# Gated windowed cross-attention with rotary embedding, then a top-4 expert mixture

A Trainium2 kernel in raw Bass, and a series of changes to it. Each change is traced through the code, then its result is given.

The kernel runs 64 attention chunks (16 units of four heads) and then 72 expert passes, with every engine on its own queue and ordered only by counting semaphores. Over the steps of the attention loop the tensor queue computes scores, transposes probabilities and multiplies by values, while the vector queue finds minima and divides, and the scalar queue takes exponentials and copies or rounds out of PSUM. A shared list of jobs (`q`, `k`, `v`, `xT`, `y`, weight pieces and others) is walked in one order by all queues, and a buffer of the PSUM pair `ring` passes from each job that uses it to the ring job two places later through `released`. Operands of the projections are split into a rounded high part on the scalar queue and a rest on the vector or Pool queue, and three products are summed. The expert phase reuses `sneg`, `prob`, `ring` and the arena, again gated by semaphore counts.

## The inputs

The reference program's inputs, by name, type and shape:

~~~text
x: float32 [4, 512, 256]
ctx_1024: float32 [4, 512, 256]
g_xattn: float32 [1]
g_ffn: float32 [1]
L0_xattn_wq: float32 [1024, 256]
L0_xattn_wk: float32 [1024, 256]
L0_xattn_wv: float32 [1024, 256]
L0_xattn_wo: float32 [256, 1024]
L0_ffn_shared_up: float32 [2, 128, 256]
L0_ffn_shared_down: float32 [2, 256, 128]
L0_ffn_routed_up: float32 [16, 128, 256]
L0_ffn_routed_down: float32 [16, 256, 128]
L0_ffn_router_w: float32 [16, 256]
~~~

## The kernel

This version passes the check below.

~~~python
from contextlib import ExitStack
import numpy as np
from concourse import mybir
F32 = mybir.dt.float32
F32R = mybir.dt.float32r
ALU = mybir.AluOpType
ACT = mybir.ActivationFunctionType
AX_X = mybir.AxisListType.X
P = 128
B, L, D = 4, 512, 256
H, DH, W = 16, 64, 64
HALF = DH // 2
ROPE_BASE = 10000.0
KC = D // P
TT = L // P
G = 4
GD = G * DH
GROUPS = H // G
UNITS = B * GROUPS
CHUNKS = UNITS * G
NS, NR, TOPK = 2, 16, 4
NE = NS + NR
SENT = 8 - TOPK
EPS = 1e-5
SCALE = float(DH) ** -0.5
MASKED = -1e30
PIECE = KC * D
WPIECES = 4 * GROUPS
RAW = 4
def products(stationary, moving):
    (sh, sl), (mh, ml) = stationary, moving
    return ((sh, mh), (sh, ml), (sl, mh))
def build(nc, x_d, ctx_d, gx_d, gf_d, w_d, e_d, rw_d, cos_d, sin_d, mask_d, ident_d, out_d):
    with ExitStack() as ctx:
        def sb(name, shape, dt=F32):
            return ctx.enter_context(nc.sbuf_tensor(name, shape, dt))
        def sem(name):
            return ctx.enter_context(nc.semaphore(name))
        x = sb("x", [P, B, TT, D])
        wh = sb("wh", [P, NE, PIECE], F32R)
        wl = sb("wl", [P, NE, PIECE], F32R)
        raw = sb("raw", [P, RAW, PIECE])
        xTh = [sb(f"xTh{i}", [P, KC, L], F32R) for i in range(2)]
        xTl = [sb(f"xTl{i}", [P, KC, L], F32R) for i in range(2)]
        craw = sb("craw", [P, KC, L])
        cos = sb("cos", [P, L])
        sin = sb("sin", [P, 2, L])
        mask = sb("mask", [P, 2, P])
        ident = sb("ident", [P, P])
        xn = sb("xn", [P, TT, D])
        stats = sb("stats", [P, TT, 6])
        mv = sb("mv", [P, TT, 2])
        vare = sb("vare", [P, TT])
        rstd = sb("rstd", [P, TT])
        mhalf = sb("mhalf", [P, TT])
        gates_in = sb("gates_in", [P, 2])
        tg = sb("tg", [P, 2])
        rw = sb("rw", [P, KC, NR])
        rwh = sb("rwh", [P, KC, NR], F32R)
        rwl = sb("rwl", [P, KC, NR], F32R)
        sizes = dict(rot1=(2, 2, L), rot2=(2, 2, L), qT=(2, 2, L), kT=(2, 2, W + L),
                     v_al=(2, TT, GD), v_sh=(2, TT, GD))
        arena = sb("arena", [P, sum(int(np.prod(s)) for s in sizes.values())])
        cuts, at = {}, 0
        for name, (a, b, c) in sizes.items():
            cuts[name] = arena[:, at:at + a * b * c].rearrange("p (a b c) -> p a b c", a=a, b=b)
            at += a * b * c
        rot1, rot2 = cuts["rot1"], cuts["rot2"]
        qT, kT = cuts["qT"], cuts["kT"]
        v_al, v_sh = cuts["v_al"], cuts["v_sh"]
        gate_bc = arena[:, 0:NR * L].rearrange("p (e n) -> p e n", e=NR)
        sneg = sb("sneg", [P, 2, TT, P])
        prob = sb("prob", [P, 3, TT, P])
        pT = sb("pT", [P, 4, TT, P])
        nmax = sb("nmax", [P, 4, TT])
        rsum = sb("rsum", [P, 4, TT])
        rinv = sb("rinv", [P, 2, TT])
        oTh = sb("oTh", [P, 2, L], F32R)
        oTl = sb("oTl", [P, 2, L], F32R)
        act_g = sneg[:, :, :, :].rearrange("p a t c -> p a (t c)")
        act_f = prob[:, :, :, :].rearrange("p a t c -> p a (t c)")
        lmax = sb("lmax", [P, TT])
        lex = sb("lex", [P, TT, NR])
        lexp = sb("lexp", [P, TT, NR])
        lsum = sb("lsum", [P, TT])
        linv = sb("linv", [P, TT])
        pr = sb("pr", [P, TT, NR + SENT])
        top = sb("top", [P, TT, 8])
        rep = sb("rep", [P, TT, NR + SENT])
        gate = sb("gate", [P, TT, NR])
        gT = craw[0:NR, 0, :]
        gT_d = nc.dram_tensor("gate_scratch", (B, NR, L), F32).ap()
        ring = [ctx.enter_context(nc.psum_tensor(f"ring{i}", [P, 2, L], F32)) for i in range(2)]
        psS = [ctx.enter_context(nc.psum_tensor(f"psS{i}", [P, TT, P], F32)) for i in range(2)]
        psT = ctx.enter_context(nc.psum_tensor("psT", [P, TT, P], F32))
        psO = ctx.enter_context(nc.psum_tensor("psO", [P, L], F32))
        in_x = [sem(f"in_x{b}") for b in range(B)]
        in_ctx = sem("in_ctx")
        in_raw = [sem(f"in_raw{i}") for i in range(RAW)]
        in_ident, in_rope = sem("in_ident"), sem("in_rope")
        in_const = sem("in_const")
        pool_init = sem("pool_init")
        w_hi = sem("w_hi")
        w_lo_v = sem("w_lo_v")
        w_lo_p = sem("w_lo_p")
        rw_hi, rw_lo = sem("rw_hi"), sem("rw_lo")
        c_hi, c_lo = sem("c_hi"), sem("c_lo")
        tg_done = sem("tg_done")
        ln_stat = sem("ln_stat")
        ln_rstd = sem("ln_rstd")
        ln_norm = sem("ln_norm")
        xT_pe, xT_hi, xT_lo = sem("xT_pe"), sem("xT_hi"), sem("xT_lo")
        qk_pe = [sem("q_pe"), sem("k_pe")]
        qk_mul = [sem("q_mul"), sem("k_mul")]
        qk_add = [sem("q_add"), sem("k_add")]
        q_in = [sem(f"q_in{i}") for i in range(2)]
        k_in = [sem(f"k_in{i}") for i in range(2)]
        v_pe, v_out = sem("v_pe"), sem("v_out")
        v_in = [sem(f"v_in{i}") for i in range(2)]
        s_pe, s_max, s_exp = sem("s_pe"), sem("s_max"), sem("s_exp")
        s_inv, s_norm = sem("s_inv"), sem("s_norm")
        p_pe, p_out = sem("p_pe"), sem("p_out")
        oT_pe, oT_hi, oT_lo = sem("oT_pe"), sem("oT_hi"), sem("oT_lo")
        y_pe, y_out = sem("y_pe"), sem("y_out")
        dve_link, pool_link = sem("dve_link"), sem("pool_link")
        r_pe, r_sub, r_exp, r_gate = sem("r_pe"), sem("r_sub"), sem("r_exp"), sem("r_gate")
        gT_pe, gT_out, gT_dram = sem("gT_pe"), sem("gT_out"), sem("gT_dram")
        gate_in = [sem(f"gate_in{i}") for i in range(NR)]
        up_pe, f_gelu, f_mul = sem("up_pe"), sem("f_gelu"), sem("f_mul")
        f_hi, f_lo, down_pe = sem("f_hi"), sem("f_lo"), sem("down_pe")
        z_out, out_done = sem("z_out"), sem("out_done")
        def slot(i):
            return i if i < NE else i - NE
        def expert_piece(e):
            return WPIECES + e
        prologue = [("ctx", 0), ("w", 0), ("w", 1), ("stat", 0), ("norm", 0), ("k", 0), ("w", 2),
                    ("xT", 0), ("v", 0), ("q", 0), ("w", 3), ("w", 4), ("w", 5), ("k", 1), ("v", 1),
                    ("w", 6), ("w", 7)]
        steps = []
        for c in range(CHUNKS + 4):
            u, k = divmod(c, 4)
            b, g = divmod(u, GROUPS)
            jobs = []
            if k == 0 and u + 1 < UNITS:
                jobs.append(("q", u + 1))
            if k == 1 and 1 <= u and u + 1 < UNITS:
                jobs.append(("k", u + 1))
            if k == 1 and g == 2 and b + 1 < B:
                jobs.append(("xT", b + 1))
            if k == 2 and 1 <= u and u + 1 < UNITS:
                jobs.append(("v", u + 1))
            if k == 3 and u >= 1:
                jobs.append(("y", u - 1))
            if k == 3 and g == 2 and b + 1 < B:
                jobs.append(("ctx", b + 1))
            if u < 2 and k >= 2:
                jobs += [("w", 8 + 4 * u + 2 * (k - 2)), ("w", 9 + 4 * u + 2 * (k - 2))]
            if k == 3 and g == 1 and b + 1 < B:
                jobs.append(("stat", b + 1))
            if k == 0 and g == 2 and b + 1 < B:
                jobs.append(("norm", b + 1))
            jobs += {(UNITS - 3, 1): [("stat", B)], (UNITS - 3, 3): [("norm", B)],
                     (UNITS - 2, 1): [("xT", B)], (UNITS - 2, 2): [("r", 0)],
                     (UNITS - 1, 0): [("gT", 0)]}.get((u, k), [])
            if (u, k) == (UNITS - 4, 0):
                jobs += [("w", expert_piece(e)) for e in range(NS)]
            if k == 0 and u >= UNITS - 2:
                first = NS + 4 * (u - (UNITS - 2))
                jobs += [("w", expert_piece(e)) for e in range(first, first + 4)]
            steps.append((c, jobs))
        attended = {2 * p + 4: p for p in range(CHUNKS // 2)}
        experts = [(b, e) for b in range(B) for e in range(NE)]
        N = len(experts)
        after = {n: [] for n in range(N + 2)}
        after[0] += [("w", expert_piece(e)) for e in range(NE - 4, NE)]
        for b in range(B - 1):
            for e, kind in ((1, "stat"), (2, "norm"), (4, "xT"), (7, "r"), (10, "gT")):
                after[b * NE + e].append((kind, b + 1 + (B if kind in ("stat", "norm", "xT") else 0)))
        for b in range(B):
            after[b * NE + NE + 1].append(("z", b))
        in_ring = ("xT", "q", "k", "v", "y", "r", "gT")
        jobs_a = [j for jobs in [prologue] + [jobs for _, jobs in steps] for j in jobs]
        ring_jobs = [j for j in jobs_a if j[0] in in_ring]
        ring_at = {j: n for n, j in enumerate(ring_jobs)}
        def banks(job):
            if job in ring_at:
                r = ring[ring_at[job] % 2]
                return [r[:, 0, :], r[:, 1, :]]
            return [psT[:, :, :].rearrange("p t c -> p (t c)"),
                    psO[:, :]]
        def both_banks(job):
            return ring[ring_at[job] % 2]
        def released(job):
            kind, n = job
            return {"xT": (xT_lo, n + 1), "q": (qk_mul[0], n + 1), "k": (qk_mul[1], n + 1),
                    "v": (v_out, n + 1), "y": (y_out, n + 1),
                    "r": (r_sub, n + 1), "gT": (gT_out, n + 1)}[kind]
        def fillings(u):
            return u // 2 + 1
        def side(j):
            return 0 if j < B else (j - B) % 2
        def wait_w_lo(eng, i):
            if i < 3:
                eng.wait_ge(w_lo_v, i + 1)
            else:
                eng.wait_ge(w_lo_p, i - 2)
        def wait_slot_free(eng, i):
            if i >= NE:
                g, m = divmod(slot(i), 4)
                eng.wait_ge(y_pe if m == 3 else v_pe, (B - 1) * GROUPS + g + 1)
        consts = 16 * 4
        block = ctx.enter_context(nc.Block())
        @block.sync
        def _(sp):
            def load_piece(i):
                if i >= RAW:
                    sp.wait_ge(w_hi, i - RAW + 1)
                    wait_w_lo(sp, i - RAW)
                src = w_d[i] if i < WPIECES else e_d[i - WPIECES]
                sp.dma_start(raw[:, i % RAW, :], src).then_inc(in_raw[i % RAW], 16)
            def load_ctx(b):
                if b:
                    sp.wait_ge(c_lo, b)
                sp.dma_start(craw[:, :, :], ctx_d[b]).then_inc(in_ctx, 16)
            def lay_heads(u, is_k):
                sp.wait_ge(qk_add[is_k], u + 1)
                if u >= 2:
                    sp.wait_ge(s_pe, G * (u - 1))
                if is_k and u < 2:
                    sp.wait_ge(pool_init, 1)
                for h in range(G):
                    for half in range(2):
                        row = (h % 2) * DH + half * HALF
                        dst = (kT[row:row + HALF, u % 2, h // 2, W:W + L] if is_k
                               else qT[row:row + HALF, u % 2, h // 2, :])
                        sp.dma_start(dst, rot1[h * HALF:(h + 1) * HALF, int(is_k), half, :]
                                     ).then_inc((k_in if is_k else q_in)[u % 2], 16)
            def shift_values(u):
                sp.wait_ge(v_out, u + 1)
                sp.dma_start(v_sh[W:P, u % 2, :, :], v_al[0:W, u % 2, :, :]).then_inc(v_in[u % 2], 16)
                sp.dma_start(v_sh[0:W, u % 2, 1:TT, :],
                             v_al[W:P, u % 2, 0:TT - 1, :]).then_inc(v_in[u % 2], 16)
            def spread_gates(b):
                sp.wait_ge(gT_out, b + 1)
                sp.dma_start(gT_d[b], gT).then_inc(gT_dram, 16)
                sp.wait_ge(gT_dram, 16 * (b + 1))
                for r in range(NR):
                    if b:
                        sp.wait_ge(f_mul, (b - 1) * NR + r + 1)
                    elif r == 0:
                        sp.wait_ge(s_pe, CHUNKS)
                    sp.dma_start(gate_bc[:, r, :],
                                 gT_d[b, r].partition_broadcast(P)).then_inc(gate_in[r], 16)
            load_ctx(0)
            sp.dma_start(x[:, 0, :, :], x_d[0]).then_inc(in_x[0], 16)
            load_piece(0)
            sp.dma_start(ident[:, :], ident_d).then_inc(in_ident, 16)
            load_piece(1)
            load_piece(2)
            sp.dma_start(cos[:, :], cos_d).then_inc(in_rope, 16)
            sp.dma_start(sin[:, :, :], sin_d).then_inc(in_rope, 16)
            load_piece(3)
            for dst, src in ((mask[:, :, :], mask_d), (rw[:, :, :], rw_d),
                             (gates_in[:, 0:1], gx_d.partition_broadcast(P)),
                             (gates_in[:, 1:2], gf_d.partition_broadcast(P))):
                sp.dma_start(dst, src).then_inc(in_const, 16)
            for b in range(1, B):
                sp.dma_start(x[:, b, :, :], x_d[b]).then_inc(in_x[b], 16)
            def store(b):
                sp.wait_ge(z_out, b + 1)
                sp.dma_start(out_d[b], x[:, b, :, :]).then_inc(out_done, 16)
            def do(job):
                kind, n = job
                if kind == "w" and n + RAW < WPIECES + NE:
                    load_piece(n + RAW)
                elif kind == "ctx" and n + 1 < B:
                    load_ctx(n + 1)
                elif kind in "qk":
                    lay_heads(n, kind == "k")
                elif kind == "v":
                    shift_values(n)
                elif kind == "gT":
                    spread_gates(n)
                elif kind == "z":
                    store(n)
            for job in jobs_a + [j for n in range(N + 2) for j in after[n]]:
                do(job)
            sp.wait_ge(out_done, 16 * B)
        @block.gpsimd
        def _(pool):
            links = [0]
            def link(ins):
                links[0] += 1
                ins.then_inc(pool_link, 1)
                pool.wait_ge(pool_link, links[0])
            pool.memset(kT[:, :, :, 0:W], 0.0)
            pool.memset(v_sh[0:W, :, 0, :], 0.0)
            pool.memset(pr[:, :, NR:], -1.0)
            pool.memset(mhalf[:, :], -0.5).then_inc(pool_init, 1)
            pool.wait_ge(pool_init, 1)
            def do(job):
                kind, n = job
                if kind == "w" and n >= 3:
                    pool.wait_ge(w_hi, n + 1)
                    pool.tensor_tensor(wl[:, slot(n), :], raw[:, n % RAW, :],
                                       wh[:, slot(n), :].bitcast(F32),
                                       ALU.subtract).then_inc(w_lo_p, 1)
                elif kind == "ctx" and n:
                    pool.wait_ge(c_hi, n + 1)
                    pool.tensor_tensor(xTl[1][:, :, :], craw[:, :, :], xTh[1][:, :, :].bitcast(F32),
                                       ALU.subtract).then_inc(c_lo, 1)
                elif kind in "qk":
                    i = "qk".index(kind)
                    pool.wait_ge(qk_mul[i], n + 1)
                    pool.tensor_tensor(rot1[:, i, :, :], rot1[:, i, :, :], rot2[:, i, :, :],
                                       ALU.add).then_inc(qk_add[i], 1)
                elif kind == "stat":
                    pool.wait_ge(ln_stat, n + 1)
                    link(pool.tensor_scalar(vare[:, :], mv[:, :, 1], EPS, None, ALU.add))
                    pool.tensor_tensor(rstd[:, :], vare[:, :], mhalf[:, :],
                                       ALU.pow).then_inc(ln_rstd, 1)
            for job in jobs_a + [j for n in range(N + 2) for j in after[n]]:
                do(job)
        @block.scalar
        def _(act):
            def round_bank_pair(dst, job, ready, done):
                act.wait_ge(ready, job[1] + 1)
                two = banks(job)
                if job in ring_at:
                    act.activation(dst[:, :, :], both_banks(job)[:, :, :], ACT.Copy).then_inc(done, 1)
                else:
                    act.activation(dst[:, 0, :], two[0], ACT.Copy)
                    act.activation(dst[:, 1, :], two[1], ACT.Copy).then_inc(done, 1)
            def do(job):
                kind, n = job
                if kind == "w":
                    act.wait_ge(in_raw[n % RAW], 16 * (n // RAW + 1))
                    wait_slot_free(act, n)
                    act.activation(wh[:, slot(n), :], raw[:, n % RAW, :], ACT.Copy).then_inc(w_hi, 1)
                elif kind == "ctx":
                    act.wait_ge(in_ctx, 16 * (n + 1))
                    if n:
                        act.wait_ge(v_pe, GROUPS * n)
                    act.activation(xTh[1][:, :, :], craw[:, :, :], ACT.Copy).then_inc(c_hi, 1)
                elif kind == "xT":
                    round_bank_pair(xTh[side(n)], job, xT_pe, xT_hi)
                elif kind == "v":
                    act.wait_ge(v_pe, n + 1)
                    if n >= 2:
                        act.wait_ge(oT_pe, 2 * (n - 1))
                        act.wait_ge(v_in[n % 2], 32 * (fillings(n) - 1))
                    act.activation(v_al[:, n % 2, :, :].rearrange("p t d -> p (t d)"),
                                   both_banks(job)[:, :, :].rearrange("p a n -> p (a n)"),
                                   ACT.Copy).then_inc(v_out, 1)
                elif kind == "r":
                    act.wait_ge(r_sub, n + 1)
                    act.activation(lexp[:, :, :], lex[:, :, :], ACT.Exp).then_inc(r_exp, 1)
            def softmax_numerator(c):
                act.wait_ge(s_max, c + 1)
                if c >= 3:
                    act.wait_ge(p_pe, c - 2)
                for t in range(TT):
                    last = act.activation(prob[:, c % 3, t, :], sneg[:, c % 2, t, :], ACT.Exp,
                                          bias=nmax[:, c % 4, t:t + 1], scale=-1.0,
                                          accum_out=rsum[:, c % 4, t:t + 1])
                last.then_inc(s_exp, 1)
            def copy_transposed(c):
                act.wait_ge(p_pe, c + 1)
                if c >= 4:
                    act.wait_ge(oT_pe, c // 2 - 1)
                act.activation(pT[:, c % 4, :, :], psT[:, :, :], ACT.Copy).then_inc(p_out, 1)
            def round_att(p):
                act.wait_ge(oT_pe, p + 1)
                if p >= 2:
                    act.wait_ge(y_pe, p // 2)
                act.activation(oTh[:, p % 2, :], psO[:, :], ACT.Copy).then_inc(oT_hi, 1)
            for job in prologue:
                do(job)
            act.wait_ge(in_const, consts)
            act.activation(tg[:, :], gates_in[:, :], ACT.Tanh).then_inc(tg_done, 1)
            act.activation(rwh[:, :, :], rw[:, :, :], ACT.Copy).then_inc(rw_hi, 1)
            for c, jobs in steps:
                if 3 <= c <= CHUNKS + 2:
                    copy_transposed(c - 3)
                if c < CHUNKS:
                    softmax_numerator(c)
                if c in attended:
                    round_att(attended[c])
                for job in jobs:
                    do(job)
            def gelu(n):
                act.wait_ge(up_pe, n + 1)
                if n >= 2:
                    act.wait_ge(f_lo, n - 1)
                act.activation(act_g[:, n % 2, :], ring[(n // 2) % 2][:, n % 2, :],
                               ACT.Gelu).then_inc(f_gelu, 1)
            def round_gated(n):
                b, e = experts[n]
                if e < NS:
                    act.wait_ge(f_gelu, n + 1)
                else:
                    act.wait_ge(f_mul, b * NR + e - NS + 1)
                if n < 2:
                    act.wait_ge(y_pe, UNITS)
                else:
                    act.wait_ge(down_pe, n - 1)
                src = act_g if e < NS else act_f
                act.activation(oTh[:, n % 2, :], src[:, n % 2, :], ACT.Copy).then_inc(f_hi, 1)
            for n in range(N + 2):
                if n < N:
                    gelu(n)
                if 1 <= n <= N:
                    round_gated(n - 1)
                for job in after[n]:
                    do(job)
        @block.vector
        def _(dve):
            links = [0]
            def link(ins):
                links[0] += 1
                ins.then_inc(dve_link, 1)
                dve.wait_ge(dve_link, links[0])
            def rest_bank_pair(dst, hi, job, hi_done, done):
                dve.wait_ge(hi_done, job[1] + 1)
                two = banks(job)
                if job in ring_at:
                    dve.tensor_tensor(dst[:, :, :], both_banks(job)[:, :, :], hi[:, :, :].bitcast(F32),
                                      ALU.subtract).then_inc(done, 1)
                else:
                    dve.tensor_tensor(dst[:, 0, :], two[0], hi[:, 0, :].bitcast(F32), ALU.subtract)
                    dve.tensor_tensor(dst[:, 1, :], two[1], hi[:, 1, :].bitcast(F32),
                                      ALU.subtract).then_inc(done, 1)
            def statistics(j):
                b = j % B
                if j < B:
                    dve.wait_ge(in_x[b], 16)
                else:
                    dve.wait_ge(y_out, GROUPS * (b + 1))
                for t in range(TT):
                    last = dve.bn_stats(stats[:, t, :], x[:, b, t, :])
                link(last)
                for t in range(TT):
                    last = dve.bn_aggr(mv[:, t, :], stats[:, t, :])
                last.then_inc(ln_stat, 1)
            def normalise(j):
                dve.wait_ge(ln_rstd, j + 1)
                if j:
                    dve.wait_ge(xT_pe, j)
                for t in range(TT):
                    last = dve.tensor_scalar(xn[:, t, :], x[:, j % B, t, :], mv[:, t, 0:1],
                                             rstd[:, t:t + 1], ALU.subtract, ALU.mult)
                last.then_inc(ln_norm, 1)
            def rotate(job):
                kind, u = job
                i = "qk".index(kind)
                dve.wait_ge(qk_pe[i], u + 1)
                if u == 0:
                    dve.wait_ge(in_rope, 32)
                else:
                    dve.wait_ge((k_in if kind == "k" else q_in)[(u - 1) % 2],
                                16 * 2 * G * fillings(u - 1))
                both = both_banks(job)
                dve.tensor_tensor(rot1[:, i, :, :], both[:, :, :],
                                  cos[:, :].unsqueeze(1).to_broadcast([P, 2, L]), ALU.mult)
                dve.tensor_tensor(rot2[:, i, :, :], both[:, ::-1, :], sin[:, :, :],
                                  ALU.mult).then_inc(qk_mul[i], 1)
            def router(b):
                job = ("r", b)
                logits = banks(job)[0][:, 0:TT * NR].rearrange("p (t e) -> p t e", t=TT)
                dve.wait_ge(r_pe, b + 1)
                link(dve.tensor_reduce(lmax[:, :], logits, AX_X, ALU.max))
                dve.tensor_tensor(lex[:, :, :], logits,
                                  lmax[:, :].unsqueeze(2).to_broadcast([P, TT, NR]),
                                  ALU.subtract).then_inc(r_sub, 1)
                dve.wait_ge(r_exp, b + 1)
                link(dve.tensor_reduce(lsum[:, :], lexp[:, :, :], AX_X, ALU.add))
                link(dve.reciprocal(linv[:, :], lsum[:, :]))
                if b == 0:
                    dve.wait_ge(pool_init, 1)
                link(dve.tensor_tensor(pr[:, :, 0:NR], lexp[:, :, :],
                                       linv[:, :].unsqueeze(2).to_broadcast([P, TT, NR]), ALU.mult))
                for t in range(TT):
                    last = dve.max(top[:, t, :], pr[:, t, 0:NR])
                link(last)
                link(dve.memset(top[:, :, TOPK:8], -1.0))
                for t in range(TT):
                    last = dve.match_replace(rep[:, t, :], top[:, t, :], pr[:, t, :], -2.0)
                link(last)
                if b:
                    dve.wait_ge(gT_pe, b)
                dve.scalar_tensor_tensor(gate[:, :, :], rep[:, :, 0:NR], -1.5, pr[:, :, 0:NR],
                                         ALU.is_lt, ALU.mult).then_inc(r_gate, 1)
            def do(job):
                kind, n = job
                if kind == "w" and n < 3:
                    dve.wait_ge(w_hi, n + 1)
                    dve.tensor_tensor(wl[:, slot(n), :], raw[:, n % RAW, :],
                                      wh[:, slot(n), :].bitcast(F32), ALU.subtract
                                      ).then_inc(w_lo_v, 1)
                elif kind == "ctx" and n == 0:
                    dve.wait_ge(c_hi, 1)
                    dve.tensor_tensor(xTl[1][:, :, :], craw[:, :, :], xTh[1][:, :, :].bitcast(F32),
                                      ALU.subtract).then_inc(c_lo, 1)
                elif kind == "stat":
                    statistics(n)
                elif kind == "norm":
                    normalise(n)
                elif kind == "xT":
                    rest_bank_pair(xTl[side(n)], xTh[side(n)], job, xT_hi, xT_lo)
                elif kind in "qk":
                    rotate(job)
                elif kind == "y":
                    b = n // GROUPS
                    dve.wait_ge(y_pe, n + 1)
                    if n:
                        dve.wait_ge(y_out, n)
                    else:
                        dve.wait_ge(tg_done, 1)
                    dve.scalar_tensor_tensor(x[:, b, :, :].rearrange("p t d -> p (t d)"),
                                             both_banks(job)[:, :, :].rearrange("p a n -> p (a n)"),
                                             tg[:, 0:1], x[:, b, :, :].rearrange("p t d -> p (t d)"),
                                             ALU.mult, ALU.add).then_inc(y_out, 1)
                elif kind == "r":
                    router(n)
                elif kind == "gT":
                    dve.wait_ge(gT_pe, n + 1)
                    if n:
                        dve.wait_ge(gT_dram, 16 * n)
                    dve.tensor_copy(gT, banks(job)[0][0:NR, :]).then_inc(gT_out, 1)
                elif kind == "z":
                    dve.wait_ge(down_pe, NE * (n + 1))
                    for i in range(2):
                        last = dve.scalar_tensor_tensor(
                            x[:, n, 2 * i:2 * i + 2, :].rearrange("p t d -> p (t d)"),
                            psS[i][:, :, :].rearrange("p t c -> p (t c)"), tg[:, 1:2],
                            x[:, n, 2 * i:2 * i + 2, :].rearrange("p t d -> p (t d)"),
                            ALU.mult, ALU.add)
                    last.then_inc(z_out, 1)
            def score_max(c):
                dve.wait_ge(s_pe, c + 1)
                if c == 0:
                    dve.wait_ge(in_const, consts)
                if c >= 2:
                    dve.wait_ge(s_exp, c - 1)
                for t in range(TT):
                    last = dve.tensor_tensor_reduce(sneg[:, c % 2, t, :], psS[c % 2][:, t, :],
                                                    mask[:, min(t, 1), :], -SCALE, -MASKED * 1e3,
                                                    ALU.add, ALU.min, nmax[:, c % 4, t:t + 1])
                last.then_inc(s_max, 1)
            def divide(c):
                dve.wait_ge(s_exp, c + 1)
                if c:
                    dve.wait_ge(s_norm, c)
                dve.reciprocal(rinv[:, c % 2, :], rsum[:, c % 4, :]).then_inc(s_inv, 1)
                dve.wait_ge(s_inv, c + 1)
                dve.tensor_tensor(prob[:, c % 3, :, :], prob[:, c % 3, :, :],
                                  rinv[:, c % 2, :].unsqueeze(2).to_broadcast([P, TT, P]),
                                  ALU.mult).then_inc(s_norm, 1)
            def rest_att(p):
                dve.wait_ge(oT_hi, p + 1)
                dve.tensor_tensor(oTl[:, p % 2, :], psO[:, :], oTh[:, p % 2, :].bitcast(F32),
                                  ALU.subtract).then_inc(oT_lo, 1)
            for job in prologue:
                do(job)
            dve.wait_ge(rw_hi, 1)
            dve.tensor_tensor(rwl[:, :, :], rw[:, :, :], rwh[:, :, :].bitcast(F32),
                              ALU.subtract).then_inc(rw_lo, 1)
            for c, jobs in steps:
                if c < CHUNKS:
                    score_max(c)
                if 1 <= c <= CHUNKS:
                    divide(c - 1)
                if c in attended:
                    rest_att(attended[c])
                for job in jobs:
                    do(job)
            def gated(n):
                b, e = experts[n]
                r = e - NS
                dve.wait_ge(f_gelu, n + 1)
                dve.wait_ge(gate_in[r], 16 * (b + 1))
                dve.wait_ge(f_hi, n - 1)
                dve.tensor_tensor(act_f[:, n % 2, :], act_g[:, n % 2, :], gate_bc[:, r, :],
                                  ALU.mult).then_inc(f_mul, 1)
            def rest_gated(n):
                b, e = experts[n]
                dve.wait_ge(f_hi, n + 1)
                src = act_g if e < NS else act_f
                dve.tensor_tensor(oTl[:, n % 2, :], src[:, n % 2, :], oTh[:, n % 2, :].bitcast(F32),
                                  ALU.subtract).then_inc(f_lo, 1)
            for n in range(N + 2):
                if n < N and experts[n][1] >= NS:
                    gated(n)
                if 1 <= n <= N:
                    rest_gated(n - 1)
                for job in after[n]:
                    do(job)
        @block.tensor
        def _(pe):
            def product(out, stationary, moving, start=True, stop=True, check=False):
                n = len(stationary)
                for i, (s, m) in enumerate(zip(stationary, moving)):
                    for j, (a, b) in enumerate(products(s, m)):
                        last = pe.matmul(out, a, b, start=start and i == 0 and j == 0,
                                         stop=stop and i == n - 1 and j == 2,
                                         skip_group_check=check)
                return last
            def weights(i):
                pe.wait_ge(w_hi, i + 1)
                wait_w_lo(pe, i)
            def cols(i, a, n):
                return wh[:, slot(i), a:a + n], wl[:, slot(i), a:a + n]
            def claim(job):
                if job in ring_at:
                    if ring_at[job] >= 2:
                        pe.wait_ge(*released(ring_jobs[ring_at[job] - 2]))
                elif job[0] == "xT":
                    pe.wait_ge(p_out, CHUNKS)
                    pe.wait_ge(oT_lo, CHUNKS // 2)
                    if job[1] > B + 1:
                        pe.wait_ge(gT_out, job[1] - B)
                elif job[0] == "r":
                    pe.wait_ge(xT_lo, B + job[1] + 1)
                elif job[0] == "gT":
                    pe.wait_ge(r_sub, job[1] + 1)
            def do(job):
                kind, n = job
                if kind not in in_ring:
                    return
                claim(job)
                two = banks(job)
                if kind == "xT":
                    if n == 0:
                        pe.wait_ge(in_ident, 16)
                    pe.wait_ge(ln_norm, n + 1)
                    for kc in range(KC):
                        for t in range(TT):
                            last = pe.transpose(two[kc][:, t * P:(t + 1) * P],
                                                xn[:, t, kc * P:(kc + 1) * P], ident[:, :])
                    last.then_inc(xT_pe, 1)
                elif kind in "qk":
                    b, g = divmod(n, GROUPS)
                    i = 4 * g + (0 if kind == "k" else 2)
                    weights(i)
                    if kind == "q":
                        pe.wait_ge(xT_lo, b + 1)
                    else:
                        pe.wait_ge(c_lo, b + 1)
                    X = 0 if kind == "q" else 1
                    for half in range(2):
                        last = product(two[half], [cols(i, kc * D + half * P, P) for kc in range(KC)],
                                       [(xTh[X][:, kc, :], xTl[X][:, kc, :]) for kc in range(KC)])
                    last.then_inc(qk_pe["qk".index(kind)], 1)
                elif kind == "v":
                    b, g = divmod(n, GROUPS)
                    i = 4 * g + 1
                    weights(i)
                    pe.wait_ge(c_lo, b + 1)
                    for t in range(TT):
                        last = product(two[t // 2][:, (t % 2) * GD:(t % 2 + 1) * GD],
                                       [(xTh[1][:, kc, t * P:(t + 1) * P],
                                         xTl[1][:, kc, t * P:(t + 1) * P]) for kc in range(KC)],
                                       [cols(i, kc * D, D) for kc in range(KC)])
                    last.then_inc(v_pe, 1)
                elif kind == "y":
                    i = 4 * (n % GROUPS) + 3
                    weights(i)
                    pe.wait_ge(oT_lo, 2 * (n + 1))
                    for t in range(TT):
                        last = product(two[t // 2][:, (t % 2) * D:(t % 2 + 1) * D],
                                       [(oTh[:, j, t * P:(t + 1) * P], oTl[:, j, t * P:(t + 1) * P])
                                        for j in range(2)],
                                       [cols(i, j * D, D) for j in range(2)])
                    last.then_inc(y_pe, 1)
                elif kind == "r":
                    pe.wait_ge(rw_lo, 1)
                    pe.wait_ge(xT_lo, B + n + 1)
                    X = side(B + n)
                    for t in range(TT):
                        last = product(two[0][:, t * NR:(t + 1) * NR],
                                       [(xTh[X][:, kc, t * P:(t + 1) * P],
                                         xTl[X][:, kc, t * P:(t + 1) * P]) for kc in range(KC)],
                                       [(rwh[:, kc, :], rwl[:, kc, :]) for kc in range(KC)])
                    last.then_inc(r_pe, 1)
                elif kind == "gT":
                    pe.wait_ge(r_gate, n + 1)
                    for t in range(TT):
                        last = pe.transpose(two[0][0:NR, t * P:(t + 1) * P], gate[:, t, :], ident[:, :])
                    last.then_inc(gT_pe, 1)
            def scores(c):
                u, h = divmod(c, G)
                rows = slice((h % 2) * DH, (h % 2) * DH + DH)
                if h == 0:
                    pe.wait_ge(q_in[u % 2], 16 * 2 * G * fillings(u))
                    pe.wait_ge(k_in[u % 2], 16 * 2 * G * fillings(u))
                if c >= 2:
                    pe.wait_ge(s_max, c - 1)
                for blk in range(L // W):
                    t, e = divmod(blk, 2)
                    last = pe.matmul(psS[c % 2][e * W:(e + 1) * W, t, :],
                                     qT[rows, u % 2, h // 2, blk * W:(blk + 1) * W],
                                     kT[rows, u % 2, h // 2, blk * W:(blk + 2) * W],
                                     start=True, stop=True)
                last.then_inc(s_pe, 1)
            def transpose_probs(c):
                pe.wait_ge(s_norm, c + 1)
                if c:
                    pe.wait_ge(p_out, c)
                for t in range(TT):
                    last = pe.transpose(psT[:, t, :], prob[:, c % 3, t, :], ident[:, :])
                last.then_inc(p_pe, 1)
            def values(p):
                u, pair = divmod(p, 2)
                pe.wait_ge(p_out, 2 * p + 2)
                if pair == 0:
                    pe.wait_ge(v_out, u + 1)
                    pe.wait_ge(v_in[u % 2], 32 * fillings(u))
                if p:
                    pe.wait_ge(oT_lo, p)
                else:
                    pe.wait_ge(pool_init, 1)
                for blk in range(L // W):
                    t, e = divmod(blk, 2)
                    v = v_al if e else v_sh
                    for h in range(2):
                        head = 2 * pair + h
                        last = pe.matmul(psO[h * DH:(h + 1) * DH, blk * W:(blk + 1) * W],
                                         v[:, u % 2, t, head * DH:(head + 1) * DH],
                                         pT[:, (2 * p + h) % 4, t, e * W:(e + 1) * W],
                                         start=True, stop=True)
                last.then_inc(oT_pe, 1)
            for job in prologue:
                do(job)
            for c, jobs in steps:
                if c < CHUNKS:
                    scores(c)
                if c in attended:
                    values(attended[c])
                for job in jobs:
                    do(job)
                if 2 <= c <= CHUNKS + 1:
                    transpose_probs(c - 2)
            def up(n):
                b, e = experts[n]
                i = expert_piece(e)
                if b == 0:
                    weights(i)
                if n < 4:
                    pe.wait_ge(*released(ring_jobs[-1]))
                    pe.wait_ge(*released(ring_jobs[-2]))
                else:
                    pe.wait_ge(f_gelu, n - 3)
                if e == 0:
                    pe.wait_ge(xT_lo, B + b + 1)
                X = side(B + b)
                product(ring[(n // 2) % 2][:, n % 2, :], [cols(i, kc * P, P) for kc in range(KC)],
                        [(xTh[X][:, kc, :], xTl[X][:, kc, :]) for kc in range(KC)]
                        ).then_inc(up_pe, 1)
            def down(n):
                b, e = experts[n]
                i = expert_piece(e)
                pe.wait_ge(f_lo, n + 1)
                if e == 0:
                    if b:
                        pe.wait_ge(z_out, b)
                    else:
                        pe.wait_ge(s_max, CHUNKS)
                for t in range(TT):
                    last = product(psS[t // 2][:, 2 * (t % 2):2 * (t % 2) + 2, :].rearrange("p a c -> p (a c)"),
                                   [(oTh[:, n % 2, t * P:(t + 1) * P], oTl[:, n % 2, t * P:(t + 1) * P])],
                                   [cols(i, D, D)], start=(e == 0 and t % 2 == 0), stop=(e == NE - 1),
                                   check=True)
                last.then_inc(down_pe, 1)
            for n in range(N + 2):
                if n < N:
                    up(n)
                if n >= 2:
                    down(n - 2)
                for job in after[n]:
                    do(job)
_OUT = ((B, L, D), "float32")
def tables():
    freqs = (1.0 / np.float32(ROPE_BASE) ** (np.arange(0, DH, 2, dtype=np.float32) / np.float32(DH)))
    ang = np.arange(L, dtype=np.float32)[:, None] * freqs.astype(np.float32)[None, :]
    cos, sin = (np.ascontiguousarray(np.tile(f(ang).astype(np.float32).T, (G, 1))) for f in (np.cos, np.sin))
    r = np.arange(P)[:, None] % W
    c = np.arange(P)[None, :]
    seen = np.where(c < W, c >= r, c - W <= r)
    first = seen & ~((np.arange(P)[:, None] < W) & (c < W))
    mask = np.stack([np.where(m, 0.0, MASKED) for m in (first, seen)], 1).astype(np.float32)
    return cos, np.ascontiguousarray(np.stack([-sin, sin], 1)), mask, np.eye(P, dtype=np.float32)
def kernel(x, ctx_1024, g_xattn, g_ffn, L0_xattn_wq, L0_xattn_wk, L0_xattn_wv, L0_xattn_wo,
           L0_ffn_shared_up, L0_ffn_shared_down, L0_ffn_routed_up, L0_ffn_routed_down,
           L0_ffn_router_w):
    import concourse.bacc as bacc
    from concourse.bass_utils import run_bass_kernel_spmd
    def a(v):
        return np.asarray(v)
    xt = a(x).reshape(B, TT, P, D).transpose(0, 2, 1, 3)
    ct = a(ctx_1024).reshape(B, L, KC, P).transpose(0, 3, 2, 1)
    wq, wk = (a(w).reshape(GROUPS, G, HALF, 2, KC, P).transpose(0, 5, 4, 3, 1, 2).reshape(GROUPS, P, PIECE)
              for w in (L0_xattn_wq, L0_xattn_wk))
    wv = a(L0_xattn_wv).reshape(GROUPS, GD, KC, P).transpose(0, 3, 2, 1).reshape(GROUPS, P, PIECE)
    wo = a(L0_xattn_wo).reshape(D, GROUPS, 2, P).transpose(1, 3, 2, 0).reshape(GROUPS, P, PIECE)
    w = np.stack([wk, wv, wq, wo], 1).reshape(WPIECES, P, PIECE)
    up = np.concatenate([a(L0_ffn_shared_up), a(L0_ffn_routed_up)]).reshape(NE, P, KC, P)
    up = up.transpose(0, 3, 2, 1).reshape(NE, P, D)
    down = np.concatenate([a(L0_ffn_shared_down), a(L0_ffn_routed_down)]).transpose(0, 2, 1)
    e = np.concatenate([up, down], 2)
    rw = a(L0_ffn_router_w).reshape(NR, KC, P).transpose(2, 1, 0)
    cos, sin, mask, ident = tables()
    arrays = dict(x=xt, ctx=ct, gx=a(g_xattn), gf=a(g_ffn), w=w, e=e, rw=rw, cos=cos, sin=sin,
                  mask=mask, ident=ident)
    arrays = {f"in_{k}": np.ascontiguousarray(v) for k, v in arrays.items()}
    nc = bacc.Bacc("TRN2", target_bir_lowering=False, num_devices=1)
    args = [nc.dram_tensor(k, v.shape, F32, kind="ExternalInput").ap() for k, v in arrays.items()]
    args.append(nc.dram_tensor("out", (B, P, TT, D), F32, kind="ExternalOutput").ap())
    build(nc, *args)
    got = run_bass_kernel_spmd(nc, [arrays], core_ids=[0]).results[0]["out"]
    return np.asarray(got).reshape(B, P, TT, D).transpose(0, 2, 1, 3).reshape(B, L, D)
~~~

## The check

Each version is built for the chip and then run in the instruction-level simulator with its race detector on. The run must end, and the outputs must be finite and agree with the reference within bounds. A version can fail by a data race (a PSUM bank conflict among them), a semaphore race, a deadlock, NaN or inf, wrong values, a read of memory that it has not written, or a refusal by the build. The simulator fills memory that was never written with NaN and refuses most reads of bytes that still belong to an earlier tile.

## Change 1, to the kernel above

~~~diff
--- before.py
+++ after.py
@@ -380,12 +380,12 @@
             act.activation(tg[:, :], gates_in[:, :], ACT.Tanh).then_inc(tg_done, 1)
             act.activation(rwh[:, :, :], rw[:, :, :], ACT.Copy).then_inc(rw_hi, 1)
             for c, jobs in steps:
-                if 3 <= c <= CHUNKS + 2:
-                    copy_transposed(c - 3)
+                if 1 <= c <= CHUNKS:
+                    copy_transposed(c - 1)
                 if c < CHUNKS:
                     softmax_numerator(c)
-                if c in attended:
-                    round_att(attended[c])
+                if c % 2 and 0 <= (c - 3) // 2 < CHUNKS // 2:
+                    round_att((c - 3) // 2)
                 for job in jobs:
                     do(job)
             def gelu(n):
~~~

On the scalar queue alone, `copy_transposed(c - 1)` replaces `copy_transposed(c - 3)` at step `c`, and `round_att` moves to odd steps. Two things are to be checked: whether the tensor queue can reach the `transpose_probs` that raises `p_pe` for each copy without needing a scalar job queued behind that copy, and whether each `round_att` can get its `oT_pe` count from `values` at the `attended` steps.

Scalar step 3 now opens with `copy_transposed(2)`, which waits for `p_pe` 3. `transpose_probs(2)` raises that count, and the tensor queue issues it last in step 4, after that step's jobs. The copies of scalar steps 1 and 2 need the ends of tensor steps 2 and 3, whose job lists hold only weight pieces, so they pass.

Step 4's tensor job is `("q", 2)`. There `i` is 4 * 2 + 2 = 10, and `weights(10)` waits for `w_hi` 11. The prologue rounds pieces 0 to 7 and scalar step 2 rounds 8 and 9, so `w_hi` stands at 10. Piece 10 is a job of scalar step 3, queued behind `copy_transposed(2)`. The copy awaits the transpose, the transpose stands behind `("q", 2)`, and `("q", 2)` awaits the piece behind the copy: the circle is closed.

`round_att(0)` could get `oT_pe` 1, since `values(0)` precedes `("q", 2)` in tensor step 4 and of these steps' work needs only `p_out` 2 from copies 0 and 1. It stands behind the parked copy and is never reached.

Verdict: it deadlocks.

Result: the version deadlocked.

~~~text
DeadlockException: Deadlock detected!
simulate(): machine quiescent with 18 timeline(s) still parked — deadlock:
  core 0 I-145: parked on SemWait { wait: SyncWait { sync_type: semaphore, id: 113, ant_name: Some("w_hi"), wait_mode: sem_ge_imm, wait_value: Some(11), wait_reg: None }, receive_overhead_ns: 0 }
  core 0 I-2204: parked on SemWait { wait: SyncWait { sync_type: semaphore, id: 143, ant_name: Some("s_exp"), wait_mode: sem_ge_imm, wait_value: Some(4), wait_reg: None }, receive_overhead_ns: 11 }
  core 0 I-3950: parked on SemWait { wait: SyncWait { sync_type: semaphore, id: 113, ant_name: Some("w_hi"), wait_mode: sem_ge_imm, wait_value: Some(11), wait_reg: None }, receive_overhead_ns: 12 }
[cut]
~~~

## Change 2, to the kernel above

~~~diff
--- before.py
+++ after.py
@@ -734,12 +734,12 @@
             for c, jobs in steps:
                 if c < CHUNKS:
                     scores(c)
-                if c in attended:
-                    values(attended[c])
+                if 1 <= c <= CHUNKS:
+                    transpose_probs(c - 1)
+                if c % 2 and 0 <= (c - 3) // 2 < CHUNKS // 2:
+                    values((c - 3) // 2)
                 for job in jobs:
                     do(job)
-                if 2 <= c <= CHUNKS + 1:
-                    transpose_probs(c - 2)
             def up(n):
                 b, e = experts[n]
                 i = expert_piece(e)
~~~

On the tensor queue alone, `transpose_probs(c - 1)` now runs right after `scores(c)`, and `values` moves to odd steps, both ahead of the step's jobs. Two things are to be checked: whether the scalar queue can raise `p_out` for each `transpose_probs` without needing a tensor job queued behind it, and whether each `values` finds `psO` released through `oT_lo` by the unmoved `round_att` and `rest_att`.

`transpose_probs(c)` waits for `p_out` of `c`, and the scalar queue still makes `copy_transposed(c - 3)` at step `c`. So the transpose of chunk 5, now ahead of the jobs in tensor step 6, waits for `p_out` 5, which `copy_transposed(4)` raises in scalar step 7. Transposes 1 to 4 need copies 0 to 3 in scalar steps 3 to 6; the scalar jobs before those copies are weight pieces only, which need no tensor work past the prologue, so `p_out` reaches 4.

Scalar step 6 ends with its jobs, and the first is `("v", 2)`, which waits for `v_pe` 3. Units 0 and 1 have brought `v_pe` to 2. The third count comes from the tensor part of `("v", 2)`, a job of tensor step 6 behind `transpose_probs(5)`. That transpose awaits copy 4, copy 4 stands behind the scalar `("v", 2)`, and that awaits the tensor job behind the transpose. Neither queue moves again.

The `psO` release holds as far as it is used: `values(1)` in tensor step 5 needs `oT_lo` 1, given by `round_att(0)` and `rest_att(0)` in step 4.

Verdict: it deadlocks.

Result: the version deadlocked.

~~~text
DeadlockException: Deadlock detected!
simulate(): machine quiescent with 25 timeline(s) still parked — deadlock:
  core 0 I-171: parked on SemWait { wait: SyncWait { sync_type: semaphore, id: 138, ant_name: Some("v_out"), wait_mode: sem_ge_imm, wait_value: Some(3), wait_reg: None }, receive_overhead_ns: 0 }
  core 0 I-2243: parked on SemWait { wait: SyncWait { sync_type: semaphore, id: 141, ant_name: Some("s_pe"), wait_mode: sem_ge_imm, wait_value: Some(8), wait_reg: None }, receive_overhead_ns: 11 }
  core 0 I-4035: parked on DeviceAcquire { device: Engine { engine: PE, component: WAIT_STAGE }, role: OTHER, parts: DeviceParts { mask: 65535, mode: 0 } }
[cut]
~~~

## Change 3, to the kernel above

~~~diff
--- before.py
+++ after.py
@@ -70,7 +70,7 @@
         v_al, v_sh = cuts["v_al"], cuts["v_sh"]
         gate_bc = arena[:, 0:NR * L].rearrange("p (e n) -> p e n", e=NR)
         sneg = sb("sneg", [P, 2, TT, P])
-        prob = sb("prob", [P, 3, TT, P])
+        prob = sb("prob", [P, 2, TT, P])
         pT = sb("pT", [P, 4, TT, P])
         nmax = sb("nmax", [P, 4, TT])
         rsum = sb("rsum", [P, 4, TT])
@@ -145,12 +145,12 @@
                 jobs.append(("q", u + 1))
             if k == 1 and 1 <= u and u + 1 < UNITS:
                 jobs.append(("k", u + 1))
-            if k == 1 and g == 2 and b + 1 < B:
+            if k == 2 and g == 2 and b + 1 < B:
                 jobs.append(("xT", b + 1))
-            if k == 2 and 1 <= u and u + 1 < UNITS:
+            if k == 2 and u >= 1:
+                jobs.append(("y", u - 1))
+            if k == 3 and 1 <= u and u + 1 < UNITS:
                 jobs.append(("v", u + 1))
-            if k == 3 and u >= 1:
-                jobs.append(("y", u - 1))
             if k == 3 and g == 2 and b + 1 < B:
                 jobs.append(("ctx", b + 1))
             if u < 2 and k >= 2:
@@ -168,7 +168,6 @@
                 first = NS + 4 * (u - (UNITS - 2))
                 jobs += [("w", expert_piece(e)) for e in range(first, first + 4)]
             steps.append((c, jobs))
-        attended = {2 * p + 4: p for p in range(CHUNKS // 2)}
         experts = [(b, e) for b in range(B) for e in range(NE)]
         N = len(experts)
         after = {n: [] for n in range(N + 2)}
@@ -357,10 +356,10 @@
                     act.activation(lexp[:, :, :], lex[:, :, :], ACT.Exp).then_inc(r_exp, 1)
             def softmax_numerator(c):
                 act.wait_ge(s_max, c + 1)
-                if c >= 3:
-                    act.wait_ge(p_pe, c - 2)
+                if c >= 2:
+                    act.wait_ge(p_pe, c - 1)
                 for t in range(TT):
-                    last = act.activation(prob[:, c % 3, t, :], sneg[:, c % 2, t, :], ACT.Exp,
+                    last = act.activation(prob[:, c % 2, t, :], sneg[:, c % 2, t, :], ACT.Exp,
                                           bias=nmax[:, c % 4, t:t + 1], scale=-1.0,
                                           accum_out=rsum[:, c % 4, t:t + 1])
                 last.then_inc(s_exp, 1)
@@ -380,12 +379,12 @@
             act.activation(tg[:, :], gates_in[:, :], ACT.Tanh).then_inc(tg_done, 1)
             act.activation(rwh[:, :, :], rw[:, :, :], ACT.Copy).then_inc(rw_hi, 1)
             for c, jobs in steps:
-                if 3 <= c <= CHUNKS + 2:
-                    copy_transposed(c - 3)
+                if 1 <= c <= CHUNKS:
+                    copy_transposed(c - 1)
                 if c < CHUNKS:
                     softmax_numerator(c)
-                if c in attended:
-                    round_att(attended[c])
+                if c % 2 and 0 <= (c - 3) // 2 < CHUNKS // 2:
+                    round_att((c - 3) // 2)
                 for job in jobs:
                     do(job)
             def gelu(n):
@@ -553,7 +552,7 @@
                     dve.wait_ge(s_norm, c)
                 dve.reciprocal(rinv[:, c % 2, :], rsum[:, c % 4, :]).then_inc(s_inv, 1)
                 dve.wait_ge(s_inv, c + 1)
-                dve.tensor_tensor(prob[:, c % 3, :, :], prob[:, c % 3, :, :],
+                dve.tensor_tensor(prob[:, c % 2, :, :], prob[:, c % 2, :, :],
                                   rinv[:, c % 2, :].unsqueeze(2).to_broadcast([P, TT, P]),
                                   ALU.mult).then_inc(s_norm, 1)
             def rest_att(p):
@@ -566,12 +565,12 @@
             dve.tensor_tensor(rwl[:, :, :], rw[:, :, :], rwh[:, :, :].bitcast(F32),
                               ALU.subtract).then_inc(rw_lo, 1)
             for c, jobs in steps:
+                if 1 <= c <= CHUNKS:
+                    divide(c - 1)
                 if c < CHUNKS:
                     score_max(c)
-                if 1 <= c <= CHUNKS:
-                    divide(c - 1)
-                if c in attended:
-                    rest_att(attended[c])
+                if c % 2 and 0 <= (c - 3) // 2 < CHUNKS // 2:
+                    rest_att((c - 3) // 2)
                 for job in jobs:
                     do(job)
             def gated(n):
@@ -707,7 +706,7 @@
                 if c:
                     pe.wait_ge(p_out, c)
                 for t in range(TT):
-                    last = pe.transpose(psT[:, t, :], prob[:, c % 3, t, :], ident[:, :])
+                    last = pe.transpose(psT[:, t, :], prob[:, c % 2, t, :], ident[:, :])
                 last.then_inc(p_pe, 1)
             def values(p):
                 u, pair = divmod(p, 2)
@@ -734,12 +733,12 @@
             for c, jobs in steps:
                 if c < CHUNKS:
                     scores(c)
-                if c in attended:
-                    values(attended[c])
+                if 1 <= c <= CHUNKS:
+                    transpose_probs(c - 1)
+                if c % 2 and 0 <= (c - 3) // 2 < CHUNKS // 2:
+                    values((c - 3) // 2)
                 for job in jobs:
                     do(job)
-                if 2 <= c <= CHUNKS + 1:
-                    transpose_probs(c - 2)
             def up(n):
                 b, e = experts[n]
                 i = expert_piece(e)
~~~

The change gives `prob` two slots, shortens the attention pipeline on the tensor, scalar and vector queues, and reorders the `xT`, `y` and `v` jobs. Two things are to be checked: whether `softmax_numerator` writes a `prob` slot only after `p_pe` shows its previous transpose finished, and whether the queues, with the reordered `ring` claims, admit an order in which every wait is met.

`softmax_numerator(c)` writes `prob[:, c % 2, t, :]`, last used by chunk `c - 2`. `divide(c - 2)` rewrites that slot and raises `s_norm`; `transpose_probs(c - 2)` awaits it and raises `p_pe` to `c - 1`, exactly the count the write awaits.

In step `c`, `scores(c)` needs `s_max` from step `c - 2`. `divide(c - 1)` needs the exponential of scalar step `c - 1`, and `transpose_probs(c - 1)` needs that divide and `copy_transposed(c - 2)` of scalar step `c - 1`. The copy and `softmax_numerator(c)` follow. At odd steps from 3 to 65 `values`, `round_att` and `rest_att` run in turn, `values` needing `p_out` of `c - 1`. All this precedes the step's jobs.

The jobs fit. `("q", 2)` in step 4 uses piece 10, rounded in step 3. `("y", j - 1)` in step 4j + 2 needs `oT_lo` 2j from step 4j + 1, and serves `round_att(2 * j)` in step 4j + 3. `("v", n)`, for `n` of 2 or more, in step 4n - 1 needs `values(2 * n - 3)` of step 4n - 3, and precedes `ctx`. Each `ring` claim awaits a job earlier in the common list, and so do the `q_in`, `k_in`, `v_out` and `v_in` waits of `scores` and `values`, so every wait is met.

Verdict: it passes the check.

Result: the version passed the check.
